# A change to a kernel

A Trainium2 kernel in raw Bass. Each change is traced through the code before it is run; then its result is given, and at the end why.

## The inputs

From the reference program:

~~~python
kernel_name = 'mk_cond_seq_d2_seqx_r8_58cd03'
~~~

The reference program's inputs, by name, type and shape:

~~~text
x: float32 [2, 512, 128]
cond_1024: float32 [2, 128]
L0_cond_ln1_g: float32 [128]
L0_cond_ln1_b: float32 [128]
L0_cond_ln2_g: float32 [128]
L0_cond_ln2_b: float32 [128]
L0_cond_ada_w: float32 [128, 768]
L0_cond_ada_b: float32 [768]
L0_cond_grid_wq: float32 [128, 128]
L0_cond_grid_wk: float32 [128, 128]
L0_cond_grid_wv: float32 [128, 128]
L0_cond_grid_wo: float32 [128, 128]
L0_cond_reg_wq: float32 [128, 128]
L0_cond_reg_wk: float32 [128, 128]
L0_cond_reg_wv: float32 [128, 128]
L0_cond_reg_wo: float32 [128, 128]
L0_cond_ent_wq: float32 [128, 128]
L0_cond_ent_wk: float32 [128, 128]
L0_cond_ent_wv: float32 [128, 128]
L0_cond_ent_wo: float32 [128, 128]
L0_cond_sem_wq: float32 [128, 128]
L0_cond_sem_wk: float32 [128, 128]
L0_cond_sem_wv: float32 [128, 128]
L0_cond_sem_wo: float32 [128, 128]
L0_cond_fus_wg: float32 [512, 4]
L0_cond_fus_bg: float32 [4]
L0_cond_fus_wo: float32 [128, 128]
L0_cond_ffn_w1: float32 [128, 512]
L0_cond_ffn_w2: float32 [512, 128]
L0_cond_ffn_w3: float32 [128, 512]
L1_cond_norm_g: float32 [128]
L1_cond_norm_b: float32 [128]
L1_cond_Wq: float32 [128, 128]
L1_cond_bq: float32 [128]
L1_cond_Wk: float32 [128, 128]
L1_cond_bk: float32 [128]
L1_cond_Wv: float32 [128, 128]
L1_cond_bv: float32 [128]
L1_cond_emb_W: float32 [128, 256]
L1_cond_emb_b: float32 [256]
L1_cond_sn_g: float32 [128]
L1_cond_sn_b: float32 [128]
L1_cond_out_W: float32 [128, 128]
L1_cond_out_b: float32 [128]
~~~

## The kernel

This version passes the check below. Parts that the changes do not touch are left out, as marked.

~~~python
from contextlib import ExitStack
import concourse.bass as bass
from concourse import mybir
F32 = mybir.dt.float32
BF16 = mybir.dt.bfloat16
ALU = mybir.AluOpType
ACT = mybir.ActivationFunctionType
AX = mybir.AxisListType
P = 128
B, S, D = 2, 512, 128
T = B * S
NT = T // P
QT = S // P
H, DH = 16, 8
G = 4
NG = H // G
F = 512
FT = F // P
# ... lines 19 to 21 left out
HALF = P // 2
# ... lines 23 to 28 left out
OUTS = 16 * 2 * 3
LOADS = 16 * 2 * 2
STEPS = 2 * B * NG
VW = 32
# ... lines 33 to 40 stand in the diff
AV_AT = (0, 2, 1, 1)
LOC_SOFT = 4
WO_AT, FOLD_AT, MT_AT = 4, 6, 11
TOKENS = 2 * NT + NT // 2
C_GAIN, C_BIAS, C_NG, C_NB, C_BK, C_COND, C_ADA, C_END = 0, 3, 6, 7, 8, 9, 11, 17
A_W, A_ID, A_GW, A_HM, A_LM, A_END = (C_END + n for n in (0, 768, 896, 1152, 1280, 1304))
R_G, R_BQ, R_BV, R_OB, R_COND, R_FB, R_END = 0, 256, 384, 512, 640, 896, 900
W_WO, W_FWO, W_FWG, W_W1, W_W3, W_W2, W_QV, W_K, W_OUT, W_END = (
    0, 512, 640, 656, 1168, 1680, 2192, 2448, 2576, 2704)
def program(nc, x, pk_a, pk_b, pk_c, rows, cst_bf, stk_c, out):
    ctx = ExitStack()
    with ctx:
# ... lines 53 to 56 left out
        qk_dram = [[nc.dram_tensor(f"qk_{t}{s}", [B * NG, G, DH, TERMS, S], BF16).ap() for s in "kq"] for t in "gs"]
        x_sb = sb("x_sb", [P, NT, D])
# ... lines 59 to 61 left out
        rw = sb("rw", [P, R_END])
# ... lines 63 to 68 left out
        prod = sb("prod", [P, 5 * NT * D])
        parts_mem = sb("parts", [P, 4, 3, B, S], BF16)
        kv = sb("kv", [P, 5, 2, NT, D])
        ql = sb("ql", [P, 2, NT, D])
# ... lines 73 to 86 left out
        ga = sb("ga", [P, 3, B])
# ... lines 88 to 91 left out
        wop = sb("wop", [P, B, 4, D + 4])
# ... lines 93 to 102 left out
        woT_sb = oev[:, :].rearrange("p (i c) -> p i c", i=4)
        ident = pa[:, A_ID:A_ID + P]
# ... lines 105 to 120 left out
        oT_sb = kvf[:, 0:2048].rearrange("p (n i c) -> p n i c", n=QT, i=4)
        xh = kvf[:, 2048:3072].rearrange("p (t d) -> p t d", t=NT)
        nT = kvf[:, 3072:4096].rearrange("p (b s) -> p b s", b=B)
# ... lines 124 to 129 left out
        u_sb = a_buf[:, 0:2].rearrange("p n g s -> p (n g s)").rearrange("p (f b s) -> p f b s", f=FT, b=B)
        kt_sb = prod[:, 0:1024].rearrange("p (t d) -> p t d", t=NT)
        qT_sb = prod[:, 1024:2048].rearrange("p (b s) -> p b s", b=B)
        hT = prod[:, 2048:3072].rearrange("p (b s) -> p b s", b=B)
        t4 = prod[:, 3072:4096].rearrange("p (b s) -> p b s", b=B)
        xgb = prod[:, 4096:5120].rearrange("p (t d) -> p t d", t=NT)
        w2g = wb[:, 0:B * F].rearrange("p (b f d) -> p b f d", b=B, f=FT)
# ... lines 137 to 152 stand in the diff
            return ps[:, i, :]
# ... lines 154 to 160 stand in the diff
            return 2 * min(j, NT) + max(j - NT, 0)
        names = """warm_in warmed x0_in x1_in pa_in pg_in wqk_in wb_in wo_in wc_in rg_in rw_in cb_in cst_in grid0_out sem0_out
          grid1_out sem1_out kv_moved out_done dve_chain act_chain gp_chain tanh_c siluT silb_ready ada_mm gr_mm ga_ready gr_ready var1 rstd1 xh1_ready xT1
# ... lines 164 to 170 stand in the diff
        sm = {n: sem(n) for n in names}
        load_done = [sem(f"load_done{u}") for u in range(4)]
        v_done = [sem(f"v_done{u}") for u in range(4)]
        m_done = [[sem(f"m_done{u}_{p}") for p in range(2)] for u in range(4)]
        def chainer(eng, s):
            count = [0]
            def link(ins):
                count[0] += 1
                ins.then_inc(s, 1)
                eng.wait_ge(s, count[0])
            return link
# ... lines 182 to 184 left out
        def _(sp):
            xs = x.rearrange("b (t p) d -> b p t d", p=P)
            sp.dma_start(x_sb[:, 0:QT, :], xs[0]).then_inc(sm["x0_in"], 16)
            sp.dma_start(pa[:, 0:A_GW], pk_a[:, 0:A_GW]).then_inc(sm["pa_in"], 16)
            sp.dma_start(wb[:, 0:512], pk_b[:, 0:512]).then_inc(sm["wqk_in"], 16)
            sp.dma_start(x_sb[:, QT:NT, :], xs[1]).then_inc(sm["x1_in"], 16)
# ... lines 191 to 193 left out
            sp.dma_start(rw[:, R_G:R_BQ], rows[:, R_G:R_BQ]).then_inc(sm["rg_in"], 16)
# ... lines 195 to 197 left out
            def parts_out(i):
# ... lines 199 to 202 left out
                for k, (j0, c, first) in enumerate(runs):
                    sp.wait_ge(sm[f"part{k + 1}"], i + 1)
                    src = parts_mem[:, n, first:first + (c if side else 1), b, :]
                    sp.dma_start(dst[:, j0:j0 + c, :], src if side else src.broadcast_to([P, c, S])) \
                        .then_inc(qk_out[ty][b], 16)
            def load(u, bg):
                for side in range(2):
                    src = qk_dram[u % 2][side].rearrange("n (p s) d j q -> n s (d j) p q", s=2)
# ... lines 211 to 213 left out
            def max_rows(step):
                u = step % 4
                sp.wait_ge(sm["mt_evac"], step + 1)
                for h in HEADS:
                    at = HALF * (h % 2) + MROW
                    sp.dma_start(stk[at:at + PARTS, u, 1, h // 2, :],
                                 mrow[PARTS * h:PARTS * (h + 1), u % 2, :]).then_inc(m_done[u][h // 2], 16)
            def neighbours():
                sp.wait_ge(sm["tok_act"], 3 * NT)
                for slot, to, at, edge, tile_to, tile_at in ((0, 1, 0, 0, 1, 0), (2, 0, 1, P - 1, 0, 1)):
                    far = P - 1 - edge
                    end = (NT - 1) * (edge > 0)
                    for dst, src in ((kv[to:to + BULK, slot], kv[at:at + BULK, 1]),
# ... lines 227 to 230 left out
                        sp.dma_start(dst, src).then_inc(sm["kv_moved"], 16)
# ... lines 232 to 239 left out
            sp.dma_start(rw[:, R_BQ:R_END], rows[:, R_BQ:R_END]).then_inc(sm["rw_in"], 16)
# ... lines 241 to 255 left out
            for pair in range(NT // 2):
                sp.wait_ge(sm["o_ready"], pair + 1)
                dst = out.rearrange("b (n t p) d -> p (b n) t d", n=2, p=P)
                sp.dma_start(dst[:, pair], x_sb[:, 2 * pair:2 * pair + 2, :]).then_inc(sm["out_done"], 16)
            sp.wait_ge(sm["out_done"], 16 * (NT // 2))
        @block.gpsimd
        def _(gp):
            link = chainer(gp, sm["gp_chain"])
# ... lines 264 to 271 left out
            gp.tensor_copy(silb[:, :, :], sil[:, 2, :].unsqueeze(2).broadcast_to([P, B, P])).then_inc(sm["silb_ready"], 1)
# ... lines 273 to 288 left out
            def split(step):
# ... lines 290 to 292 left out
                gp.wait_ge(sm["s_max"], 16 * (step + 1))
# ... lines 294 to 297 left out
                gp.tensor_tensor(r, m, mprt[:, par, :, :, 0], ALU.subtract).then_inc(sm["split_step"], 1)
# ... lines 299 to 301 left out
                gp.tensor_tensor(mprt[:, par, :, :, 2], r, mprt[:, par, :, :, 1], ALU.subtract).then_inc(sm["m_split"], 1)
# ... lines 303 to 321 left out
            def local_part(n):
# ... lines 323 to 335 left out
                elif n == LOC_SOFT:
                    gp.wait_ge(sm["loc_max"], 1)
                    gp.tensor_tensor(l5[:, 0:3, :], l5[:, 0:3, :], lsm[:, 0:1, :].broadcast_to([P, 3, NT * H]), ALU.subtract)
                    gp.tensor_tensor(l5[:, 3:5, :], l5[:, 3:5, :], lsm[:, 1:2, :].broadcast_to([P, 2, NT * H]),
                                     ALU.subtract).then_inc(sm["loc_soft"], 1)
                elif n == LOC_SOFT + 2:
                    gp.wait_ge(sm["loc_exp"], 1)
                    link(gp.tensor_tensor(lsm[:, :, :], l5[:, 0:4:3, :], l5[:, 1:5:3, :], ALU.add))
                    gp.tensor_tensor(lsm[:, 0, :], lsm[:, 0, :], l5[:, 2, :], ALU.add).then_inc(sm["loc_sum"], 1)
# ... lines 345 to 407 left out
        def max_evac(act, step, par):
            act.wait_ge(sm["mt_ready"], step + 1)
            act.activation(mrow[:, par, :], bank(7)[0:3 * G, 0:S // 2].bitcast(BF16), ACT.Copy).then_inc(sm["mt_evac"], 1)
        @block.scalar
        def _(act):
            link = chainer(act, sm["act_chain"])
            act.wait_ge(sm["pa_in"], 16)
            act.activation(sil[:, 0, :], pa[:, C_COND:C_COND + B], ACT.Tanh, scale=0.5).then_inc(sm["tanh_c"], 1)
# ... lines 416 to 422 left out
            for i in range(9):
# ... lines 424 to 428 left out
                if i >= 1:
                    b, n = (i - 1) // 4, (i - 1) % 4
                    act.wait_ge(sm["resid1"], i)
                    act.activation(parts_mem[:, n, 1, b, :], resid[(i - 1) % 4], ACT.Copy).then_inc(sm["part2"], 1)
                if i == 3:
                    nx1(1)
            def wo_evac():
                act.wait_ge(sm["woT"], 1)
                act.activation(woT_sb, bank(7).rearrange("p (i c) -> p i c", i=4), ACT.Copy).then_inc(sm["woT_sb"], 1)
            for t in range(NT):
                act.wait_ge(sm["tok_mm"], t + 1)
                bk = bank(token_bank(t))
                act.activation(ql[:, :, t, :], bk[:, 0:256].rearrange("p (a d) -> p a d", a=2), ACT.Copy, scale=SCALE) \
                    .then_inc(sm["tok_act"], 1)
                act.activation(vc[:, :, NG * (t // QT):NG * (t // QT + 1), t % QT, :],
                               bk[:, 256:512].rearrange("p (a g c) -> p a g c", a=2, g=NG), ACT.Copy) \
# ... lines 445 to 448 left out
            for j in range(NT, TOKENS):
                act.wait_ge(sm["tok_mm"], j + 1)
                src = bank(token_bank(j))
                if j < 2 * NT:
                    dst = kv[:, 1:4:2, :, j - NT, :]
                    act.activation(dst, src.rearrange("p (n a d) -> p n a d", n=2, a=2), ACT.Copy).then_inc(sm["tok_act"], 1)
                else:
                    t = 2 * (j - 2 * NT)
                    act.activation(kv[:, 4, :, t:t + 2, :], src.rearrange("p (t a d) -> p a t d", t=2, a=2), ACT.Copy) \
# ... lines 458 to 462 left out
            def o_evac(n):
                act.wait_ge(sm["a_free"], 4 * n + 2)
                act.wait_ge(sm["ot_ready"], n + 1)
                act.activation(oev[:, :], bank(6), ACT.Copy).then_inc(sm["o_evac"], 1)
            def step(n):
                for kt in range(QT):
                    if 4 * n + kt >= A_BUFS:
                        act.wait_ge(sm["a_free"], 4 * n + kt - A_BUFS + 3)
                    for pos, h in enumerate(HEADS):
                        act.wait_ge(sm["st_ready"], 16 * n + 4 * kt + pos + 1)
                        act.activation(a_buf[:, (4 * n + kt) % A_BUFS, h, :], bank(st_bank(n, kt, pos)), ACT.Exp) \
                            .then_inc(sm["st_free"], 1)
                        if kt == 1 and pos == 3:
                            o_evac(n)
                            if n + 1 < STEPS:
                                max_evac(act, n + 1, (n + 1) % 2)
# ... lines 479 to 489 stand in the diff
            for n in range(STEPS):
                step(n)
# ... lines 492 to 498 stand in the diff
                act.wait_ge(sm["h_mm"], 2 * n + 1)
                if n >= 2:
                    act.wait_ge(sm["h_v"], n - 1)
                act.activation(th[:, n % 2], bank(2 + 2 * (n % 2)), ACT.Tanh, scale=0.5).then_inc(sm["h_tanh"], 1)
            def nx3(b):
                act.wait_ge(sm["xT3"], b + 1)
                act.activation(nT[:, b, :], bank(LAST[b][0]), ACT.Identity, scale=pa[:, C_NG:C_NG + 1],
                               bias=pa[:, C_NB:C_NB + 1]).then_inc(sm["nx3"], 1)
            def k_exp(b):
                act.wait_ge(sm["k_max"], b + 1)
                act.activation(kx[:, b, :], bank(LAST[b][2]), ACT.Exp, bias=ksm[:, b, 2:3],
                               accum_out=ksm[:, b, 3:4]).then_inc(sm["k_exp"], 1)
            def v_copy(b):
                act.wait_ge(sm["qv_mm"], 2 * (b + 1))
                act.activation(v_sb[:, QT * b:QT * (b + 1), :], bank(LAST[b][1]).rearrange("p (t d) -> p t d", t=QT),
                               ACT.Copy).then_inc(sm["v_ready"], 1)
            def q_exp(b):
                act.wait_ge(sm["q_max"], b + 1)
                qb = q_sb[:, QT * b:QT * (b + 1), :]
                act.activation(qb, qb, ACT.Exp).then_inc(sm["q_exp"], 1)
            def k_copy(b):
                act.wait_ge(sm["kt_mm"], b + 1)
                act.activation(kt_sb[:, QT * b:QT * (b + 1), :], bank(LAST[b][2]).rearrange("p (t d) -> p t d", t=QT),
                               ACT.Copy).then_inc(sm["kt_sb"], 1)
            def q_copy(b):
                act.wait_ge(sm["qT"], b + 1)
                act.activation(qT_sb[:, b, :], bank(LAST[b][0]), ACT.Copy).then_inc(sm["qT_sb"], 1)
            def h4(b):
                act.wait_ge(sm["xT4"], b + 1)
                act.activation(hT[:, b, :], bank(LAST[b][0]), ACT.Identity, scale=ga[:, 2, b:b + 1],
                               bias=ba[:, 2, b:b + 1]).then_inc(sm["h4"], 1)
                act.wait_ge(sm["h4"], b + 1)
# ... lines 531 to 550 stand in the diff
            h_tanh(1, 2)
            h_tanh(1, 3)
            nx3(0)
            k_exp(0)
# ... lines 555 to 567 left out
        def _(dve):
            link = chainer(dve, sm["dve_chain"])
            def normalise(k, t, dst, src):
                return dve.tensor_scalar(dst, src, mv[:, k, t, 0:1], rstd[:, k, t:t + 1], ALU.subtract, ALU.mult)
            dve.memset(parts_mem[:, 0, 0, 0, :], 0.0).then_inc(sm["warm_in"], 1)
            def stats1(b):
                dve.wait_ge(sm[f"x{b}_in"], 16)
                for t in range(QT * b, QT * (b + 1)):
                    ins = dve.bn_stats(bst[:, t, :], x_sb[:, t, :])
                link(ins)
# ... lines 578 to 582 left out
            link(dve.scalar_tensor_tensor(sil[:, 1, :], sil[:, 0, :], 1.0, pa[:, C_COND:C_COND + B], ALU.add, ALU.mult))
            dve.tensor_scalar(sil[:, 2, :], sil[:, 1, :], 0.5, None, ALU.mult).then_inc(sm["siluT"], 1)
            dve.wait_ge(sm["var1"], 1)
            dve.wait_ge(sm["rstd1"], 1)
            for t in range(QT):
                normalise(0, t, xh1[:, t, :], x_sb[:, t, :]).then_inc(sm["xh1_ready"], 1)
# ... lines 589 to 596 left out
            dve.tensor_tensor(ba[:, :, :], ba[:, :, :], ada[:, 3:6, :], ALU.add).then_inc(sm["ga_ready"], 1)
            stats1(1)
            def second_norm():
                dve.wait_ge(sm["var1"], 2)
                dve.wait_ge(sm["rstd1"], 2)
                for t in range(QT, NT):
                    normalise(0, t, xh1[:, t, :], x_sb[:, t, :]).then_inc(sm["xh1_ready"], 1)
            for i in range(8):
# ... lines 605 to 608 left out
                dve.scalar_tensor_tensor(resid[i % 4], bank(4 + n), SCALE if n % 2 else 1.0, parts_mem[:, n, 0, b, :],
                                         ALU.mult, ALU.subtract).then_inc(sm["resid1"], 1)
                if 1 <= i <= 4:
                    dve.wait_ge(sm["resid1"], i)
                    dve.wait_ge(sm["part2"], i)
                    dve.tensor_tensor(parts_mem[:, i - 1, 2, 0, :], resid[i - 1], parts_mem[:, i - 1, 1, 0, :],
                                      ALU.subtract).then_inc(sm["part3"], 1)
                if i == 0:
                    second_norm()
            def row_max(step, r):
# ... lines 619 to 621 left out
                dve.tensor_reduce(mneg[:, step % 2, r:r + 1], bank(s_bank(step, r)), AX.X, ALU.max, negate=True) \
                    .then_inc(sm["s_max"], 1)
            def o_inv(n):
                t7 = bank(7).rearrange("p (n c) -> p n c", c=VW)
                dve.wait_ge(sm["ot_ready"], n + 2)
                dve.reciprocal(orec[:, :].unsqueeze(2), t7[:, :, DH:DH + 1]).then_inc(sm["o_rec"], 1)
            def o_norm(n, ty, slot):
                t4d = bank(7).rearrange("p (q h c) -> p q h c", q=QT, c=VW)
                dve.wait_ge(sm["o_rec"], n + 1)
                dst = o_sb[:, ty, :, slot, :].rearrange("p q (h d) -> p q h d", d=DH)
                inv = orec[:, :].rearrange("p (q h) -> p q h", q=QT).unsqueeze(3).broadcast_to([P, QT, G, DH])
                dve.tensor_tensor(dst, t4d[:, :, :, 0:DH], inv, ALU.mult).then_inc(sm["o_norm"], 1)
            def fold(k):
                i, n, bk = ((0, 3, 6), (3, 1, 7))[k // 3]
                src = bank(bk)[:, 0:n * (D + 4)].rearrange("p (i c) -> p i c", i=n)
                b = k % 3
                if k == 0:
                    dve.wait_ge(sm["fold_mm"], 1)
                if b < B:
                    dve.tensor_tensor(wop[:, b, i:i + n, 0:D], src[:, :, 0:D],
                                      gr[:, b:b + 1, 0:D].broadcast_to([P, n, D]), ALU.mult)
                else:
                    ins = dve.tensor_copy(wop[:, :, i:i + n, D:D + 4],
                                          src[:, :, D:D + 4].unsqueeze(1).broadcast_to([P, B, n, 4]))
                if k == 5:
                    ins.then_inc(sm["fold_sb"], 1)
                    dve.wait_ge(sm["fold_sb"], 1)
                    dve.memset(bank(6), 1.0).then_inc(sm["primed"], 1)
            def gate_rows():
                dve.wait_ge(sm["gr_mm"], 1)
                dve.wait_ge(sm["rg_in"], 16)
                link(dve.tensor_tensor(gr[:, :, :], bank(6).rearrange("p (b c) -> p b c", b=B),
                                       rw[:, R_G:R_G + 256].unsqueeze(1).broadcast_to([P, B, 256]), ALU.add))
                dve.tensor_scalar(gr[:, :, D:2 * D], gr[:, :, D:2 * D], 0.5, None, ALU.mult).then_inc(sm["gr_ready"], 1)
# ... lines 656 to 662 left out
                        fold(k)
            def step_max(n):
                ahead = n + 2 < STEPS
# ... lines 666 to 674 stand in the diff
                        link(dve.tensor_tensor(lsm[:, :, :], l5[:, 0:4:3, :], l5[:, 1:5:3, :], ALU.max))
                        dve.tensor_tensor(lsm[:, 0, :], lsm[:, 0, :], l5[:, 2, :], ALU.max).then_inc(sm["loc_max"], 1)
# ... lines 677 to 714 stand in the diff
                    ins = dve.bn_stats(bst[:, QT * b + t, :], src[:, t, :])
                link(ins)
                for t in range(QT):
                    ins = dve.bn_aggr(mv[:, k, QT * b + t, :], bst[:, QT * b + t, :])
                ins.then_inc(ready, 1)
            def xhat(k, b, src, var, inv, ready):
                dve.wait_ge(inv, b + 1)
                dve.wait_ge(var, b + 1)
                for t in range(QT):
                    normalise(k, QT * b + t, xh[:, QT * b + t, :], src[:, t, :]).then_inc(ready, 1)
            def tiles(b):
                return x_sb[:, QT * b:QT * (b + 1), :]
            def early_stats2(b):
                dve.wait_ge(sm["x1_step"], 16 * b + 8)
                for t in range(2):
                    dve.bn_stats(bst[:, QT * b + t, :], tiles(b)[:, t, :])
            def stats2(b):
                dve.wait_ge(sm["x1_step"], 16 * (b + 1))
                norm_stats(1, b, tiles(b), sm["var2"], done=2)
# ... lines 734 to 741 stand in the diff
                dve.scalar_tensor_tensor(hv[:, n % 2], th[:, n % 2], 1.0, bank(2 + 2 * (n % 2)), ALU.add, ALU.mult) \
                    .then_inc(sm["h_v"], 1)
                dve.wait_ge(sm["h_v"], n + 1)
                dve.wait_ge(sm["h_mm"], 2 * n + 2)
                dve.tensor_tensor(u_sb[:, f, b, :], hv[:, n % 2], bank(3 + 2 * (n % 2)), ALU.mult).then_inc(sm["u_ready"], 1)
            def x2(b):
                dve.wait_ge(sm["y_mm"], b + 1)
                dve.tensor_tensor(tiles(b), bank(6).rearrange("p (t d) -> p t d", t=QT), tiles(b), ALU.add) \
# ... lines 750 to 754 left out
            def k_max(b):
                k = ksm[:, b, :]
                dve.wait_ge(sm["k_mm"], b + 1)
                bk = pa[:, C_BK:C_BK + 1]
                link(dve.tensor_reduce(k[:, 0:1], bank(LAST[b][2]), AX.X, ALU.max, negate=True))
                dve.scalar_tensor_tensor(k[:, 2:3], k[:, 0:1], bk, bk, ALU.subtract, ALU.add).then_inc(sm["k_max"], 1)
            def heads(b):
                return q_sb[:, QT * b:QT * (b + 1), :].rearrange("p t (h d) -> p (t h) d", d=DH)
            def q_max(b):
                dve.wait_ge(sm["qv_mm"], 2 * b + 1)
                qh = bank(LAST[b][0]).rearrange("p (g d) -> p g d", d=DH)
                link(dve.tensor_reduce(qmx[:, b, :], qh, AX.X, ALU.max))
                dve.tensor_tensor(heads(b), qh, qmx[:, b, :].unsqueeze(2).broadcast_to([P, QT * H, DH]), ALU.subtract) \
                    .then_inc(sm["q_max"], 1)
            def q_sums(b):
                dve.wait_ge(sm["q_exp"], b + 1)
                link(dve.tensor_reduce(qsm[:, b, :], heads(b), AX.X, ALU.add))
                link(dve.reciprocal(qsm[:, b, :], qsm[:, b, :]))
            def context(b):
                dve.wait_ge(sm["k_exp"], b + 1)
                link(dve.reciprocal(ksm[:, b, 4:5], ksm[:, b, 3:4]))
                dve.wait_ge(sm["ctx_mm"], b + 1)
                dve.scalar_tensor_tensor(ctx_sb[:, b, :], bank(LAST[b][1])[:, 0:D], ksm[:, b, 4:5], hmask,
                                         ALU.mult, ALU.mult).then_inc(sm["ctx_sb"], 1)
            def y4(b):
                dve.wait_ge(sm["yl_mm"], b + 1)
                yb = xh[:, QT * b:QT * (b + 1), :]
                dve.tensor_tensor(yb.rearrange("p t (h d) -> p (t h) d", d=DH),
                                  bank(LAST[b][2]).rearrange("p (g d) -> p g d", d=DH),
                                  qsm[:, b, :].unsqueeze(2).broadcast_to([P, QT * H, DH]), ALU.mult) \
                    .then_inc(sm["y4_done"], 1)
            def stats4(b):
                dve.wait_ge(sm["y4_done"], b + 1)
                norm_stats(3, b, xh[:, QT * b:QT * (b + 1), :], sm["var4"])
            def xh4(b):
                xhat(3, b, xh[:, QT * b:QT * (b + 1), :], sm["var4"], sm["rstd4"], sm["xh4_ready"])
            def silu4(b):
                dve.wait_ge(sm["h4_tanh"], b + 1)
                dve.scalar_tensor_tensor(t4[:, b, :], t4[:, b, :], 1.0, hT[:, b, :], ALU.add, ALU.mult) \
                    .then_inc(sm["u4"], 1)
            def result(b):
                dve.wait_ge(sm["gb_ready"], b + 1)
                for half in range(2):
                    t = slice(QT * b + 2 * half, QT * b + 2 * half + 2)
# ... lines 799 to 824 stand in the diff
            xh3(0)
            ffn(1, 2)
            ffn(1, 3)
# ... lines 828 to 848 left out
        def _(pe):
# ... lines 850 to 852 left out
            for _ in range(WARM):
# ... lines 854 to 861 left out
            def transposes(bk, src, dst, ready, base):
                for t in range(QT):
                    pe.wait_ge(ready, base + t + 1)
                    ins = pe.transpose(bank(bk)[:, P * t:P * (t + 1)], src[:, base + t, :], ident)
                ins.then_inc(dst, 1)
# ... lines 867 to 897 left out
            def keep_warm(bk, n):
                for _ in range(n):
                    pe.matmul(bank(bk)[:, 0:2 * P], ident_b, cb[:, 0:2 * P], start=True, stop=True)
# ... lines 901 to 912 left out
            def wo_transposes():
                pe.wait_ge(sm["wo_in"], 16)
                for i in range(4):
                    ins = pe.transpose(bank(7)[:, P * i:P * (i + 1)], wc[:, W_WO + P * i:W_WO + P * (i + 1)], ident)
                ins.then_inc(sm["woT"], 1)
            def wo_fold():
                pe.wait_ge(sm["woT_sb"], 1)
                pe.wait_ge(sm["gr_ready"], 1)
                for i in range(4):
                    dst = bank(6 + i // 3)[:, (D + 4) * (i % 3):(D + 4) * (i % 3 + 1)]
                    pe.matmul(dst[:, 0:D], woT_sb[:, i, :], wc[:, W_FWO:W_FWO + D], start=True, stop=True)
                    ins = pe.matmul(dst[:, D:D + 4], woT_sb[:, i, :], wc[:, W_FWG + 4 * i:W_FWG + 4 * (i + 1)],
                                    start=True, stop=True)
                ins.then_inc(sm["fold_mm"], 1)
            def score(step, r):
# ... lines 928 to 930 left out
                if step >= 2:
                    pe.wait_ge(sm["s_max"], 16 * step + r + 1 - (2 if 16 * (step - 2) + r < 2 else 3))
                elif half == 0 and 16 * step + r >= 4:
                    pe.wait_ge(sm["s_max"], 16 * step + r - 2)
# ... lines 935 to 944 left out
                        ins.then_inc(sm["s_ready"], 1)
            def score_t(step, kt, h):
                u, half, pair = step % 4, h % 2, h // 2
# ... lines 948 to 955 stand in the diff
                    ins.then_inc(sm["st_ready"], 1)
            def score_t_diag(step, kt, h, f):
                half = h % 2
                if step % 2 == 0:
                    at, part = diag_part(half, kt, f, True)
                    ins = pe.matmul(bank(st_bank(step, kt, HEADS.index(h)))[:, at], ident_h(half, f), part,
                                    start=False, stop=f == 1)
                    if f == 1:
                        ins.then_inc(sm["st_ready"], 1)
            def weighted(step, kt):
                u = step % 4
                pe.wait_ge(sm["st_free"], 16 * step + 4 * kt + 4)
                if kt == 0:
                    pe.wait_ge(v_done[u], step // 4 + 1)
                    pe.wait_ge(sm["o_evac"], step + 1)
                for h in range(G):
                    ins = pe.matmul(bank(6)[VW * h:VW * (h + 1), :], vb[:, u, kt, h, :],
                                    a_buf[:, (4 * step + kt) % A_BUFS, h, :], start=kt == 0, stop=kt == QT - 1)
                ins.then_inc(sm["a_free"], 1)
            def o_back(n):
                if n + 1 < STEPS:
                    pe.wait_ge(sm["mt_evac"], n + 2)
                else:
                    pe.wait_ge(sm["o_norm"], n)
                pe.wait_ge(sm["o_evac"], n + 1)
                for q in range(QT):
                    ins = pe.transpose(bank(7)[:, P * q:P * (q + 1)], oev[:, P * q:P * (q + 1)], ident)
                ins.then_inc(sm["ot_ready"], 1)
            def max_t(step):
                pe.wait_ge(sm["m_split"], step + 1)
                if step >= 2:
                    pe.wait_ge(sm["o_norm"], step - 1)
                elif step == 1:
                    pe.wait_ge(sm["mt_evac"], 1)
                for q in range(QT):
                    ins = pe.transpose(bank(7)[0:PARTS * G, HALF * q:HALF * (q + 1)].bitcast(BF16),
                                       mprt[:, step % 2, q].rearrange("p h c -> p (h c)"), ident_b)
                ins.then_inc(sm["mt_ready"], 1)
# ... lines 994 to 1005 left out
            for i in range(4 * G):
# ... lines 1007 to 1012 left out
                if i == MT_AT:
                    pe.wait_ge(sm["fold_sb"], 1)
                    max_t(0)
            pe.wait_ge(sm["tok_act"], token_done(TOKENS))
            pe.wait_ge(sm["s_max"], 2 * 4 * G)
            for h in HEADS:
                if h % 2 == 1:
                    pe.wait_ge(m_done[0][h // 2], 32)
                score_t(0, 0, h)
                for f in range(2):
                    score_t_diag(0, 0, h, f)
            def out_t(t):
                b, q = t // QT, t % QT
# ... lines 1026 to 1053 stand in the diff
                s, t = (n + 2, 4 * kt + j), (n, kt + 1, HEADS[j])
                if kt == QT - 1:
                    t = (n + 1, 0, HEADS[j])
                    if n + 1 < STEPS and j % 2 == 0:
                        pe.wait_ge(m_done[(n + 1) % 4][j // 2], 32 * ((n + 1) // 4 + 1))
                ahead, more = n + 2 < STEPS, t[0] < STEPS
                if ahead:
                    score(*s)
                if more:
                    score_t(*t)
                for f in range(2):
                    if ahead:
# ... lines 1066 to 1076 stand in the diff
                elif n > 0:
                    weighted(n - 1, QT - 1)
            def step(n):
                for kt in range(QT):
                    if kt == 0 and n + 2 < STEPS:
                        pe.wait_ge(load_done[(n + 2) % 4], LOADS * ((n + 2) // 4 + 1))
                    for j in range(G):
# ... lines 1084 to 1096 stand in the diff
                if n >= 2:
                    pe.wait_ge(sm["u_ready"], n - 1)
                for k, w in enumerate((W_W1, W_W3)):
                    pe.matmul(bank(2 + 2 * (n % 2) + k), wc[:, w + P * f:w + P * (f + 1)], nT[:, b, :],
                              start=True, stop=True).then_inc(sm["h_mm"], 1)
            def ffn_out(b, f):
# ... lines 1103 to 1108 stand in the diff
                    ins = pe.matmul(bank(6)[:, P * t:P * (t + 1)], u_sb[:, f, b, P * t:P * (t + 1)],
                                    w2g[:, b, f, :], start=f == 0 and t == 0,
                                    stop=f == FT - 1 and t == QT - 1)
                if f == FT - 1:
                    ins.then_inc(sm["y_mm"], 1)
            def kqv(b):
                x0, x1, x2 = LAST[b]
                pe.wait_ge(sm["nx3"], b + 1)
                pe.wait_ge(sm["nx2"], B)
                pe.wait_ge(sm["bias_ready"], 1)
                pe.matmul(bank(x2), wc[:, W_K:W_K + D], nT[:, b, :], start=True, stop=True).then_inc(sm["k_mm"], 1)
                for n in range(2):
                    dst = bank((x0, x1)[n])
                    pe.matmul(dst, ones_b[:, :], brow[:, n, :], start=True, stop=False)
                    for t in range(QT):
                        ins = pe.matmul(dst[:, P * t:P * (t + 1)], nT[:, b, P * t:P * (t + 1)],
                                        wc[:, W_QV + D * n:W_QV + D * (n + 1)], start=False, stop=t == QT - 1)
                    ins.then_inc(sm["qv_mm"], 1)
            def k_back(b):
                pe.wait_ge(sm["k_exp"], b + 1)
                for t in range(QT):
                    ins = pe.transpose(bank(LAST[b][2])[:, P * t:P * (t + 1)], kx[:, b, P * t:P * (t + 1)], ident)
                ins.then_inc(sm["kt_mm"], 1)
            def q_back(b):
                pe.wait_ge(sm["q_exp"], b + 1)
                for t in range(QT):
                    ins = pe.transpose(bank(LAST[b][0])[:, P * t:P * (t + 1)], q_sb[:, QT * b + t, :], ident)
                ins.then_inc(sm["qT"], 1)
            def context(b):
                pe.wait_ge(sm["kt_sb"], b + 1)
                pe.wait_ge(sm["v_ready"], b + 1)
                for t in range(QT):
                    ins = pe.matmul(bank(LAST[b][1])[:, 0:D], kt_sb[:, QT * b + t, :], v_sb[:, QT * b + t, :],
# ... lines 1142 to 1150 left out
            def last_product(b):
                pe.wait_ge(sm["u4"], b + 1)
                pe.wait_ge(sm["wz_ready"], 1)
                for half in range(2):
                    for j in range(2):
                        t = 2 * half + j
                        ins = pe.matmul(bank(LAST[b][1 - half])[:, P * j:P * (j + 1)], t4[:, b, P * t:P * (t + 1)],
# ... lines 1158 to 1186 stand in the diff
            out_product(7)
            h_products(0, 2)
# ... lines 1189 to 1200 stand in the diff
            for f in range(FT):
                ffn_out(1, f)
            xT3(0)
# ... lines 1204 to 1214 left out
            keep_warm(5, 24)
            xT4(0)
            keep_warm(5, 6)
            xT4(1)
            last_product(0)
            keep_warm(5, 4)
            last_product(1)
def _constants():
# ... lines 1223 to 1248 left out
    ahead = np.concatenate([(diag + i[None, :] - i[:, None])[:HALF, :HALF]] * 2, 0)
# ... lines 1250 to 1293 left out
~~~

## The check

Each version is built for the chip and then run in the instruction-level simulator with its race detector on. The run must end, and the outputs must be finite and agree with the reference within bounds. A version can fail by a data race, a semaphore race, a deadlock, NaN or inf, wrong values, a read of memory that it has not written, or a refusal by the build. The simulator fills memory that was never written with NaN and refuses most reads of bytes that still belong to an earlier tile.

## Change 1, to the kernel above

~~~diff
--- before.py
+++ after.py
@@ -33,8 +33,8 @@
 WARM = 15
 WARM_S = 8
 A_BUFS = 3
-T_AT = (5, 7, 9, 11)
-O_AT = (10, 11)
+PAIRED = STEPS - 2
+FREE_ST = 16 * PAIRED + 4
 BULK = 112
 HEADS = (1, 0, 3, 2)
 BACK_AT = (2, 3)
@@ -137,16 +137,16 @@
         wzg = wb[:, B * F:B * (F + D)].rearrange("p (b d) -> p b d", b=B)
         brem = wb[:, B * (F + D):B * (F + D) + 2 * D]
         small = ql[:, 0].rearrange("p t d -> p (t d)")
-        gate = small[:, 0:32].rearrange("p (k j c) -> p k j c", k=NT // 2, j=2)
-        gate_r = small[:, 32:48].rearrange("p (k n j) -> p k n j", k=NT // 2, n=2)
-        gate_3 = small[:, 48:80].rearrange("p (k j c) -> p k j c", k=NT // 2, j=2)
+        gate = small[:, 0:32].rearrange("p (b t c) -> p b t c", b=B, t=QT)
+        gate_r = small[:, 32:48].rearrange("p (b n t) -> p b n t", b=B, n=2)
         qmx = small[:, 96:224].rearrange("p (b c) -> p b c", b=B)
         qsm = small[:, 224:352].rearrange("p (b c) -> p b c", b=B)
         ksm = small[:, 352:368].rearrange("p (b c) -> p b c", b=B)
         cgb = small[:, 368:624].rearrange("p (b d) -> p b d", b=B)
         cgh = small[:, 624:880].rearrange("p (b d) -> p b d", b=B)
-        OUT_BANKS = ((0, 1, 7), (2, 3, 4), (0, 1, 6), (0, 1, 7))
-        OW = D + 4
+        P_BANK = (1, 0, 2, 3, 7, 0, 1, 7)
+        LG_BANK = (0, 6)
+        OUT_T = (0, 1, 0, 1, 0, 4, 5, 7)
         LAST = ((0, 1, 7), (2, 3, 4))
         ps = ctx.enter_context(nc.psum_tensor("ps", [P, 8, 512], F32))
         def bank(i):
@@ -154,7 +154,8 @@
         def s_bank(step, r):
             return r % 2 + 2 * (r // 2 % 2) if step < 2 else (16 * (step - 2) + r) % 3
         def st_bank(step, kt, pos):
-            return 3 + (16 * step + 4 * kt + pos) % 3
+            tile = 16 * step + 4 * kt + pos
+            return 3 + tile % 3 if tile < FREE_ST else 2 + (tile - FREE_ST) % 4
         def token_bank(j):
             return 2 + j if j < 4 else 4 + j % 2
         def token_done(j):
@@ -164,7 +165,7 @@
           nx_ready nxs_ready qk_mm part1 resid1 part2 part3 tok_mm tok_act ones_set
           primed s_ready s_max split_step m_split mt_ready mt_evac st_ready st_free a_free o_evac ot_ready o_norm o_rec
           loc_scores loc_max loc_soft loc_exp loc_sum loc_inv loc_out
-          woT woT_sb fold_mm fold_sb oT oT_sb p_mm logits gate_exp x1_step
+          woT woT_sb fold_mm fold_sb oT oT_sb p_mm lg_mm logits gate_exp x1_step
           var2 rstd2 xh2_ready xT2 nx2 h_mm h_tanh h_v u_ready y_mm x2_done
           var3 rstd3 xh3_ready xT3 nx3 qv_mm k_mm q_max q_exp k_max k_exp kt_mm kt_sb ctx_mm ctx_sb qT qT_sb
           yl_mm var4 rstd4 xh4_ready xT4 h4 h4_tanh u4 z_mm o_ready gb_ready w2_ready wz_ready v_ready bias_ready y4_done""".split()
@@ -479,11 +480,11 @@
                     if n == LOC_SOFT + 2 and kt == 0:
                         act.wait_ge(sm["loc_soft"], 1)
                         act.activation(ls[:, :], ls[:, :], ACT.Exp).then_inc(sm["loc_exp"], 1)
-                    if n == STEPS - 1 and kt == 3:
+                    if n == STEPS - 1 and kt == 1:
                         gate_exp(0)
-            def gate_exp(k):
-                act.wait_ge(sm["logits"], k + 1)
-                act.activation(gate[:, k], gate[:, k], ACT.Exp).then_inc(sm["gate_exp"], 1)
+            def gate_exp(b):
+                act.wait_ge(sm["logits"], b + 1)
+                act.activation(gate[:, b], gate[:, b], ACT.Exp).then_inc(sm["gate_exp"], 1)
             act.wait_ge(sm["grid1_out"], OUTS)
             act.wait_ge(sm["sem1_out"], OUTS)
             act.wait_ge(sm["primed"], 1)
@@ -492,7 +493,7 @@
             o_evac(STEPS)
             def nx2(b):
                 act.wait_ge(sm["xT2"], b + 1)
-                act.activation(nT[:, b, :], bank((5, 0)[b]), ACT.Identity, scale=ga[:, 1, b:b + 1],
+                act.activation(nT[:, b, :], bank(1), ACT.Identity, scale=ga[:, 1, b:b + 1],
                                bias=ba[:, 1, b:b + 1]).then_inc(sm["nx2"], 1)
             def h_tanh(b, f):
                 n = FT * b + f
@@ -531,20 +532,14 @@
                 act.activation(t4[:, b, :], hT[:, b, :], ACT.Tanh, scale=0.5).then_inc(sm["h4_tanh"], 1)
             def o_copy(t):
                 act.wait_ge(sm["oT"], t + 1)
-                act.activation(oT_sb[:, t % QT], bank(5 + t % 2 * 2).rearrange("p (i c) -> p i c", i=4), ACT.Copy) \
+                act.activation(oT_sb[:, t % QT], bank(OUT_T[t]).rearrange("p (i c) -> p i c", i=4), ACT.Copy) \
                     .then_inc(sm["oT_sb"], 1)
+            for t in range(QT, NT):
+                o_copy(t)
             gate_exp(1)
-            o_copy(4)
-            o_copy(5)
-            o_copy(6)
-            o_copy(7)
             nx2(0)
-            gate_exp(2)
-            h_tanh(0, 0)
-            h_tanh(0, 1)
-            gate_exp(3)
-            h_tanh(0, 2)
-            h_tanh(0, 3)
+            for f in range(FT):
+                h_tanh(0, f)
             nx2(1)
             h_tanh(1, 0)
             h_tanh(1, 1)
@@ -666,9 +661,9 @@
                 for r in range(4 * G):
                     if ahead:
                         row_max(n + 2, r)
-                    if r == (12 if ahead else 10):
+                    if ahead and r == 12:
                         o_inv(n)
-                    if r == (13 if ahead else 11):
+                    if ahead and r == 13:
                         o_norm(n, (n + 1) % 2, (n + 1) // 2)
                     if n == LOC_SOFT and r == 3:
                         dve.wait_ge(sm["loc_scores"], 1)
@@ -677,38 +672,32 @@
                     if n == LOC_SOFT + 5 and r == 3:
                         dve.wait_ge(sm["loc_sum"], 1)
                         dve.reciprocal(lsm[:, :, :], lsm[:, :, :]).then_inc(sm["loc_inv"], 1)
-                    if n == STEPS - 2 and r in T_AT:
-                        t = T_AT.index(r)
-                        dve.wait_ge(sm["oT"], t + 1)
-                        dve.tensor_copy(oT_sb[:, t], bank(t % 2).rearrange("p (i c) -> p i c", i=4)) \
-                            .then_inc(sm["oT_sb"], 1)
-            def gate_logits(k):
-                g, g3 = gate[:, k], gate_3[:, k]
-                b0, _, b3 = OUT_BANKS[k]
+            def o_take(t):
+                dve.wait_ge(sm["oT"], t + 1)
+                dve.tensor_copy(oT_sb[:, t], bank(OUT_T[t]).rearrange("p (i c) -> p i c", i=4)).then_inc(sm["oT_sb"], 1)
+            def gate_logits(b):
+                g = gate[:, b]
+                lg = bank(LG_BANK[b])[:, 0:4 * QT].rearrange("p (t c) -> p t c", t=QT)
+                dve.wait_ge(sm["lg_mm"], b + 1)
+                link(dve.tensor_tensor(g, lg, rw[:, R_FB:R_FB + 4].unsqueeze(1).broadcast_to([P, QT, 4]), ALU.add))
+                link(dve.tensor_reduce(gate_r[:, b, 0], g, AX.X, ALU.max))
+                dve.tensor_tensor(g, g, gate_r[:, b, 0].unsqueeze(2).broadcast_to([P, QT, 4]), ALU.subtract) \
+                    .then_inc(sm["logits"], 1)
+            def gates(b):
+                g = gate[:, b]
+                dve.wait_ge(sm["gate_exp"], b + 1)
+                link(dve.tensor_reduce(gate_r[:, b, 1], g, AX.X, ALU.add))
+                link(dve.reciprocal(gate_r[:, b, 1], gate_r[:, b, 1]))
+                link(dve.tensor_tensor(g, g, gate_r[:, b, 1].unsqueeze(2).broadcast_to([P, QT, 4]), ALU.mult))
+            def x1_pair(k):
                 dve.wait_ge(sm["p_mm"], 2 * (k + 1))
-                first3 = ps[:, b0:b0 + 2, 0:3 * OW].rearrange("p j (i c) -> p j c i", i=3)
-                fourth = bank(b3)[:, 0:2 * OW].rearrange("p (j c) -> p j c", j=2)
-                dve.tensor_reduce(g, first3[:, :, D:OW, :], AX.X, ALU.add)
-                link(dve.tensor_tensor(g3, fourth[:, :, D:OW], rw[:, R_FB:R_FB + 4].unsqueeze(1).broadcast_to([P, 2, 4]),
-                                       ALU.add))
-                link(dve.tensor_tensor(g, g, g3, ALU.add))
-                link(dve.tensor_reduce(gate_r[:, k, 0], g, AX.X, ALU.max))
-                dve.tensor_tensor(g, g, gate_r[:, k, 0].unsqueeze(2).broadcast_to([P, 2, 4]), ALU.subtract) \
-                    .then_inc(sm["logits"], 1)
-            def x1_pair(k):
-                g = gate[:, k]
-                dve.wait_ge(sm["gate_exp"], k + 1)
-                link(dve.tensor_reduce(gate_r[:, k, 1], g, AX.X, ALU.add))
-                link(dve.reciprocal(gate_r[:, k, 1], gate_r[:, k, 1]))
-                link(dve.tensor_tensor(g, g, gate_r[:, k, 1].unsqueeze(2).broadcast_to([P, 2, 4]), ALU.mult))
                 for m in range(8):
                     j, i = m % 2, m // 2
                     t = 2 * k + j
                     if m >= 2:
                         dve.wait_ge(sm["x1_step"], 8 * k + m - 1)
-                    src = bank(OUT_BANKS[k][j])[:, OW * i:OW * i + D] if i < 3 else \
-                        bank(OUT_BANKS[k][2])[:, OW * j:OW * j + D]
-                    dve.scalar_tensor_tensor(x_sb[:, t, :], src, g[:, j, i:i + 1], x_sb[:, t, :], ALU.mult, ALU.add) \
+                    dve.scalar_tensor_tensor(x_sb[:, t, :], bank(P_BANK[t])[:, P * i:P * (i + 1)],
+                                             gate[:, t // QT, t % QT, i:i + 1], x_sb[:, t, :], ALU.mult, ALU.add) \
                         .then_inc(sm["x1_step"], 1)
             def norm_stats(k, b, src, ready, done=0):
                 for t in range(done, QT):
@@ -734,8 +723,20 @@
             def xh2(b):
                 xhat(1, b, tiles(b), sm["var2"], sm["rstd2"], sm["xh2_ready"])
             l5 = ls[:, :].rearrange("p (n c) -> p n c", n=5)
-            for n in range(STEPS):
+            for n in range(STEPS - 2):
                 step_max(n)
+            o_take(0)
+            o_take(1)
+            o_inv(STEPS - 2)
+            o_norm(STEPS - 2, (STEPS - 1) % 2, (STEPS - 1) // 2)
+            o_take(2)
+            o_take(3)
+            gate_logits(0)
+            gates(0)
+            o_inv(STEPS - 1)
+            o_norm(STEPS - 1, STEPS % 2, STEPS // 2)
+            x1_pair(0)
+            early_stats2(0)
             def ffn(b, f):
                 n = FT * b + f
                 dve.wait_ge(sm["h_tanh"], n + 1)
@@ -799,26 +800,22 @@
                     dve.wait_ge(sm["z_mm"], 2 * b + half + 1)
                     z = bank(LAST[b][1 - half])[:, 0:2 * D].rearrange("p (t d) -> p t d", t=2)
                     dve.tensor_tensor(x_sb[:, t, :], z, xgb[:, t, :], ALU.add).then_inc(sm["o_ready"], 1)
-            gate_logits(0)
-            x1_pair(0)
-            gate_logits(1)
             o_inv(STEPS)
             o_norm(STEPS, 1, B * NG)
-            early_stats2(0)
             x1_pair(1)
             stats2(0)
+            gate_logits(1)
             xh2(0)
-            gate_logits(2)
+            gates(1)
             x1_pair(2)
             early_stats2(1)
             ffn(0, 0)
+            x1_pair(3)
+            stats2(1)
             ffn(0, 1)
-            gate_logits(3)
-            x1_pair(3)
+            xh2(1)
             ffn(0, 2)
-            stats2(1)
             ffn(0, 3)
-            xh2(1)
             x2(0)
             ffn(1, 0)
             ffn(1, 1)
@@ -948,8 +945,10 @@
                 at = HALF * half
                 pos = HEADS.index(h)
                 tile = 16 * step + 4 * kt + pos
+                if tile == FREE_ST:
+                    pe.wait_ge(sm["s_max"], 16 * STEPS)
                 if tile >= 3:
-                    pe.wait_ge(sm["st_free"], tile - 2)
+                    pe.wait_ge(sm["st_free"], tile - (2 if tile <= FREE_ST else 3))
                 ins = pe.matmul(bank(st_bank(step, kt, pos)), stk[at:at + MROW + PARTS, u, 0, pair, P * kt:P * (kt + 1)],
                                 stk[at:at + MROW + PARTS, u, 1, pair, :], start=True, stop=u % 2 == 1)
                 if u % 2 == 1:
@@ -1026,28 +1025,36 @@
                 if t == 0:
                     pe.wait_ge(sm["loc_out"], 1)
                     pe.wait_ge(sm["s_max"], 16 * STEPS)
+                elif t in (2, 3):
+                    pe.wait_ge(sm["oT_sb"], t - 1)
                 elif t == QT:
+                    pe.wait_ge(sm["x1_step"], 8)
                     pe.wait_ge(sm["o_norm"], STEPS + 1)
-                elif t not in (1, QT + 1):
-                    pe.wait_ge(sm["oT_sb"], t - 1)
                 def tile(ty):
                     first = b * NG + 1
                     return o_sb[:, ty, q, first:first + NG, :].rearrange("p g c -> p (g c)")
                 srcs = [tile(0), o_loc[:, 0, t, :], o_loc[:, 1, t, :], tile(1)]
                 for i, src in enumerate(srcs):
-                    ins = pe.transpose(bank((t % 2, 5 + t % 2 * 2)[b])[:, P * i:P * (i + 1)], src, ident)
+                    ins = pe.transpose(bank(OUT_T[t])[:, P * i:P * (i + 1)], src, ident)
                 ins.then_inc(sm["oT"], 1)
+            def out_logits(b):
+                pe.wait_ge(sm["oT_sb"], QT * (b + 1))
+                for t in range(QT):
+                    for i in range(4):
+                        ins = pe.matmul(bank(LG_BANK[b])[:, 4 * t:4 * (t + 1)], oT_sb[:, t, i, :], wop[:, b, i, D:D + 4],
+                                        start=i == 0, stop=i == 3)
+                ins.then_inc(sm["lg_mm"], 1)
             def out_product(t):
-                k, j = t // 2, t % 2
-                pe.wait_ge(sm["oT_sb"], (QT, QT, NT, NT)[k])
-                if k == 0:
-                    pe.wait_ge(sm["o_norm"], STEPS)
-                elif k >= 2:
-                    pe.wait_ge(sm["x1_step"], 8 if k == 2 else 24)
-                    pe.wait_ge(sm["o_evac"], STEPS + 1)
+                if t == 1:
+                    pe.wait_ge(sm["logits"], 1)
+                elif 2 <= t < 4:
+                    pe.wait_ge(sm["st_free"], 16 * STEPS - 5 + t)
+                elif t == 6:
+                    pe.wait_ge(sm["nx2"], 1)
+                elif t == 7:
+                    pe.wait_ge(sm["x1_step"], 24)
                 for i in range(4):
-                    bk, c = (OUT_BANKS[k][j], OW * i) if i < 3 else (OUT_BANKS[k][2], OW * j)
-                    ins = pe.matmul(bank(bk)[:, c:c + OW], oT_sb[:, t % QT, i, :], wop[:, t // QT, i, :],
+                    ins = pe.matmul(bank(P_BANK[t])[:, P * i:P * (i + 1)], oT_sb[:, t % QT, i, :], wop[:, t // QT, i, 0:D],
                                     start=True, stop=True)
                 ins.then_inc(sm["p_mm"], 1)
             def score_pair(n, kt, j):
@@ -1066,11 +1073,17 @@
                         score_diag(*s, f)
                     if more:
                         score_t_diag(*t, f)
-                r = 4 * kt + j
-                if n == STEPS - 2 and r in T_AT:
-                    out_t(T_AT.index(r))
-                elif n == STEPS - 1 and r in O_AT:
-                    out_product(O_AT.index(r))
+            def turned_pair(n, kt, j):
+                t = (n, kt + 1) if kt < QT - 1 else (n + 1, 0)
+                if t[0] == STEPS:
+                    return
+                if kt == QT - 1:
+                    pe.wait_ge(m_done[t[0] % 4][j // 2], 32 * (t[0] // 4 + 1))
+                score_t(*t, HEADS[j])
+                score_t(*t, HEADS[j + 1])
+                for f in range(2):
+                    score_t_diag(*t, HEADS[j], f)
+                    score_t_diag(*t, HEADS[j + 1], f)
             def weighted_behind(n, kt):
                 if kt > 0:
                     weighted(n, kt - 1)
@@ -1084,13 +1097,39 @@
                         score_pair(n, kt, j)
                         if j == AV_AT[kt]:
                             weighted_behind(n, kt)
-                        if (kt, j) == (BACK_AT if n + 1 < STEPS else (2, 0)):
+                        if (kt, j) == BACK_AT:
                             o_back(n)
-                    if kt == 0 and n + 1 < STEPS:
+                    if kt == 0:
                         max_t(n + 1)
-            for n in range(STEPS):
+            def last_steps():
+                n = STEPS - 2
+                for kt in range(QT):
+                    turned_pair(n, kt, 0)
+                    weighted_behind(n, kt)
+                    turned_pair(n, kt, 2)
+                    if kt == 0:
+                        max_t(n + 1)
+                    if kt == 2:
+                        o_back(n)
+                    out_t(kt)
+                n = STEPS - 1
+                for kt in range(QT):
+                    turned_pair(n, kt, 0)
+                    weighted_behind(n, kt)
+                    turned_pair(n, kt, 2)
+                    if kt == 0:
+                        out_logits(0)
+                    if kt == 1:
+                        out_product(0)
+                    if kt == 2:
+                        o_back(n)
+                        out_product(1)
+                out_product(2)
+                weighted(n, QT - 1)
+                out_product(3)
+            for n in range(STEPS - 2):
                 step(n)
-            weighted(STEPS - 1, QT - 1)
+            last_steps()
             def h_products(b, f):
                 n = FT * b + f
                 pe.wait_ge(sm["nx2"], b + 1)
@@ -1103,6 +1142,7 @@
                 pe.wait_ge(sm["u_ready"], FT * b + f + 1)
                 if f == 0:
                     pe.wait_ge(sm["w2_ready"], b + 1)
+                    pe.wait_ge(sm["logits"], B)
                     if b > 0:
                         pe.wait_ge(sm["x2_done"], b)
                 for t in range(QT):
@@ -1158,29 +1198,27 @@
                                         wzg[:, b, :], start=True, stop=True)
                     ins.then_inc(sm["z_mm"], 1)
             def xT2(b):
-                pe.wait_ge(sm["oT_sb"], NT)
-                transposes((5, 0)[b], xh, sm["xT2"], sm["xh2_ready"], QT * b)
+                pe.wait_ge(sm["x1_step"], (8, 32)[b])
+                transposes(1, xh, sm["xT2"], sm["xh2_ready"], QT * b)
             def xT3(b):
                 transposes(LAST[b][0], xh, sm["xT3"], sm["xh3_ready"], QT * b)
             def xT4(b):
                 transposes(LAST[b][0], xh, sm["xT4"], sm["xh4_ready"], QT * b)
             pe.wait_ge(sm["wc_in"], 16)
-            for t in range(2, QT):
-                out_product(t)
-            pe.wait_ge(sm["x1_step"], 8)
+            pe.wait_ge(sm["o_norm"], STEPS)
             pe.wait_ge(sm["o_evac"], STEPS + 1)
             for q in range(QT):
                 ins = pe.transpose(bank(7)[:, P * q:P * (q + 1)], oev[:, P * q:P * (q + 1)], ident)
             ins.then_inc(sm["ot_ready"], 1)
+            keep_warm(6, 4)
             for t in range(QT, NT):
                 out_t(t)
-            pe.wait_ge(sm["oT_sb"], NT)
-            keep_warm(5, 8)
+            keep_warm(6, 8)
+            out_logits(1)
             out_product(4)
             out_product(5)
-            keep_warm(5, 4)
             xT2(0)
-            keep_warm(7, 8)
+            keep_warm(4, 6)
             h_products(0, 0)
             h_products(0, 1)
             out_product(6)
@@ -1189,12 +1227,11 @@
             ffn_out(0, 0)
             h_products(0, 3)
             ffn_out(0, 1)
+            keep_warm(7, 8)
+            xT2(1)
             ffn_out(0, 2)
-            keep_warm(7, 8)
+            h_products(1, 0)
             ffn_out(0, 3)
-            xT2(1)
-            keep_warm(7, 8)
-            h_products(1, 0)
             h_products(1, 1)
             h_products(1, 2)
             h_products(1, 3)
~~~

### Trace

1. Hunks in order.
- Constants: `PAIRED` = 14 and `FREE_ST` = 228 replace `T_AT` and `O_AT`.
- Views and banks: `gate` and `gate_r` become per batch; `P_BANK`, `LG_BANK`, `OUT_T` replace `OUT_BANKS`.
- `st_bank`: tiles from 228 rotate over banks 2 to 5.
- Semaphores: `lg_mm` is added.
- ACT: `gate_exp(0)` moves to step 15, kt 1; `nx2` reads bank 1; `o_copy` uses `OUT_T`; the tail is reordered.
- DVE: `step_max` stops after 13; `o_take`, `gate_logits`, `gates`, `x1_pair` are rewritten and the tail is reordered.
- PE: `score_t` waits, `out_t`, `out_logits`, `out_product`, `turned_pair`, `last_steps`, `ffn_out`, `xT2` and the tail change.

2. Tile banks. STEPS is 16, so there are 256 tiles. Tiles 225, 226, 227 sit in banks 3, 4, 5. Tile 228 takes bank 2, which belonged to scores; does a row maximum still read it? `pe.wait_ge(sm["s_max"], 16 * STEPS)` needs all 256, and the last `score` is (15, 15), issued in step 13. Tile 229 (bank 3) waits `st_free` 226, so 225 is read. Tile 230 waits 227, tile 231 waits 228, and tile 232 (bank 2) waits 229, so 228 is read. Tile 255 (bank 5) waits 252, so 251 is read. Each reuse has its count.

3. `turned_pair`. Tiles (14,0) come from `score_pair(13,3,j)`. In step 14, kt 0 to 2 issue (14,1) to (14,3), and kt 3 issues (15,0). Step 14 is even, so its increment comes from the diagonal with f = 1, in the order of the two heads; step 15 increments in `score_t`. The PE completes matmuls in order, so `st_ready` counts in tile order. The second tile of a pair asks only for tiles at least two back, already made ready. For step 15, `m_done[3][j//2]` must reach 128 at j = 0 and j = 2: four uses times two DMAs of 16, with heads 1,0 in pair 0 and 3,2 in pair 1. This agrees.

4. Attention bookkeeping. `weighted_behind(14,0)` runs `weighted(13,3)`; step 15 ends with `weighted(15,2)`, then (15,3). All 64 occur once. ACT's buffer wait 4n+kt and its `o_evac` wait 4n+2 imply an offset of two in `a_free`; the lines giving it are left out and unchanged.
`max_t(15)` waits `o_norm` 14, supplied inside `step_max(13)`. `o_back(14)` waits `mt_evac` 16; `o_back(15)` waits `o_norm` 15, supplied by `o_norm(14)`. Bank 7 passes from reader to writer each time.

5. Does the DVE order now close a cycle? DVE runs `o_take(0)`, `o_take(1)`, `o_inv(14)`, `o_norm(14)`, `o_take(2)`, `o_take(3)`. PE issues `out_t(0)`, `out_t(1)`, then `o_back(14)`, then `out_t(2)` waiting `oT_sb` 1 and `out_t(3)` waiting 2. No wait points ahead.
In step 15, `out_logits(0)` waits `oT_sb` 4, DVE forms `logits` 1, and ACT takes `gate_exp(0)` after kt 1. ACT's preceding `o_evac(15)` needs `weighted(14,3)` and `o_back(14)`, both issued before `out_logits(0)`. DVE's `gates(0)` follows, then `o_inv(15)` waits `ot_ready` 17 from `o_back(15)`, which precedes `out_product(1)`. `x1_pair(0)` waits `p_mm` 2. It terminates.

6. Data for batch 0. `out_t(0)` waits `loc_out` and s_max; slots 1 to 4 of both types need `o_norm(8)`, and `max_t(15)` has already waited for 14. The GpSimd lines for `loc_out` are left out; its printed DVE partners are at steps 4 and 9, still inside the shortened loop, and its ACT partner at step 6. `oT_sb` overlays `kvf`; the copies still follow `loc_out` through `oT`. The gate columns in `ql` follow the same chain. `rw[:, R_FB:R_FB+4]` was read earlier too, after products issued in step 15; whatever `rw_in` wait covers it is in lines left out.

7. Banks of batch 0 products. `out_product(0)` has no wait of its own and takes bank 1: was `out_t(3)` copied out? `out_logits(0)` waited for `oT_sb` 4 just before on the PE. `out_product(1)` takes bank 0, read by `gate_logits(0)`; `logits` 1 follows that linked read. `out_product(2)` waits `st_free` 253: tile 252 is bank 2. `out_product(3)` waits 254: tile 253 is bank 3. All closed.

8. Tail transposes. `o_norm` 16 frees bank 7, and `o_evac` 17 frees bank 6 before `keep_warm(6, 4)`. `out_t(4)` waits `x1_step` 8 (bank 0 free) and `o_norm` 17 (bank 7 and slot 8 ready). Banks 4 and 5 held tiles 254 and 255; `weighted(15,3)` waited `st_free` 256. Does ACT overwrite `oT_sb` while products 2 and 3 read it? `o_copy(4)` waits `oT` 5, raised by a transpose issued after them, and the Trainium skill's TensorE page states that MATMULs complete in program order.

9. `out_logits(1)` in bank 6 waits `oT_sb` 8. Its `start=i == 0` clears bits for the whole bank, as the Trainium skill's PSUM page states, but the four groups run one after another, so no open group loses bits and finished data stays. `out_product(4)` (bank 7) and 5 (bank 0) follow that same wait, so `o_copy(7)` and `o_copy(4)` have read. `xT2(0)` in bank 1 waits `x1_step` 8, after `x1_pair(0)`. DVE reads `lg` as its only PSUM tensor; shapes are [P,4,4] and [P,4].

10. FFN banks. `h_products(0,0)` writes banks 2 and 3 with no direct wait on `x1_pair(1)`. Could they meet? It waits `nx2` 1, from `xT2`, from `xh2_ready`, from `var2`, whose `stats2(0)` waits `x1_step` 16. Closed. Banks 4 and 5 were copied under `oT_sb` 8. `out_product(6)` (bank 1) waits `nx2` 1; `out_product(7)` (bank 7) waits `x1_step` 24. `ffn_out(0,0)` in bank 6 waits `logits` 2.

11. `keep_warm(7, 8)` overwrites bank 7, read by `x1_pair(3)`. The preceding `ffn_out(0,1)` waits `u_ready` 2; DVE reaches `ffn(0,1)` only past `stats2(1)`, which waits `x1_step` 32. Closed. `xT2(1)` in bank 1 waits 32 itself.

12. Tail liveness. `h_products(0,3)` waits `u_ready` 2, whose DVE step lies behind `x1_pair(3)`, which needs `p_mm` 8; both products are issued first. `xT2(1)` needs `xh2(1)`, right after `ffn(0,1)`. `h_products(1,0)` needs `nx2` 2, behind `h_tanh(0,3)`, whose h product is issued and whose `h_v` 2 exists. `ffn_out(0,3)` then allows `x2(0)`. `kqv` keeps its `nx2` B wait, covering bank 1. The producer of `rstd2` is left out but its inputs `var2` are still supplied in order.

13. No fault was found. The riskiest access is the unguarded-looking `keep_warm(7, 8)` beside `x1_pair(3)`, closed by `dve.wait_ge(sm["x1_step"], 16 * (b + 1))` ahead of `u_ready` 2. Residual doubt lies in the left-out GpSimd lines. The forecast is that the version passes.

Verdict before the run: it passes the check (chance of passing: 85 in 100).

### Result

The version passed the check. It also gave the right result on a Trainium2 chip.

## Why change 1 passed

A near version failed with a data race:

~~~text
PsumBankConflict: PSUM bank conflict (core 0): PE WRITE(ps) and the earlier Activation READ(ps) both use PSUM bank 2, partitions 0-31, and nothing orders them: the earlier instruction is Activation instruction #335 and engine PE is only synchronized with Activation instructions through #334.
Prior Instruction I-1342 : ACT Activation wait:S[st_ready]>=253 out=[dt.float32@parts_set+512:[[6144, 128], [1, 512]]] in=[dt.float32@ps_set+1024:[[4096, 128], [1, 512]], 0, 1, 0] func=ActivationFunctionType.Exp  update:S[st_free]++1
[cut]
~~~

From that version to this one:

~~~diff
--- before.py
+++ after.py
@@ -1049,5 +1049,5 @@
                     pe.wait_ge(sm["logits"], 1)
                 elif 2 <= t < 4:
-                    pe.wait_ge(sm["st_free"], 16 * STEPS - 6 + t)
+                    pe.wait_ge(sm["st_free"], 16 * STEPS - 5 + t)
                 elif t == 6:
                     pe.wait_ge(sm["nx2"], 1)
@@ -1206,4 +1206,5 @@
                 transposes(LAST[b][0], xh, sm["xT4"], sm["xh4_ready"], QT * b)
             pe.wait_ge(sm["wc_in"], 16)
+            pe.wait_ge(sm["o_norm"], STEPS)
             pe.wait_ge(sm["o_evac"], STEPS + 1)
             for q in range(QT):
~~~

The easiest place to break is the early start of `out_product(2)` in bank 2, which the last score tiles also use (only since this change). Tile 252 is 16 * 15 + 4 * 3 + 0. With `FREE_ST` = 228 its bank is 2 + (252 - 228) % 4 = 2. Its Exp is the 253rd, so the bank is free only at `st_free` 253. `pe.wait_ge(sm["st_free"], 16 * STEPS - 5 + t)` gives 253 for t = 2. For t = 3 it gives 254, which covers tile 253 in bank 3.

The near version waited 16 * STEPS - 6 + t, that is 252, one Exp short. The message matches: the unordered read is in bank 2, waits `st_ready` 253, and is instruction #335, while PE is synchronized only through #334.

The other added line, `pe.wait_ge(sm["o_norm"], STEPS)`, holds the tail transposes into bank 7 until `o_norm(15)` has read it. The `o_evac` wait that follows it orders ACT only. Without the added line a second conflict is likely; no message names it (not run separately).

The deciding rule, that two engines may not touch one PSUM bank and quadrant unordered, comes from the message and the Trainium skill's PSUM page.

The trace in hindsight. Step 7 decided it: "`out_product(2)` waits `st_free` 253: tile 252 is bank 2", with 254 for bank 3. Those are the counts that the near version missed by one. Step 8 closed the other differing line with "`o_norm` 16 frees bank 7". Step 13 instead named `keep_warm(7, 8)` as riskiest; its closing line does hold.

The result settles, for the check, the doubts resting on left-out lines: the `a_free` offset in step 4, the `loc_out` producer and the `rw_in` wait in step 6, and the producer of `rstd2` in step 12. The chip run gave the right result separately.

To carry over. When a product is moved up into PSUM banks that a rotating tile sequence still uses, compute which tile last holds each bank and, where the reader's semaphore rises once per tile from 0, require the reader's count to be at least that zero-based tile index plus one. Check separately every other engine that reads a reused bank, as `o_norm` does here.
